# A change to a kernel

A Trainium2 kernel in Tile. Each change is traced through the code before it is run; then its result is given, and at the end why.

## The inputs

From the reference program:

~~~python
kernel_name = 'mk_decoder_preln_d1_seqx_r4_4b78f9'
~~~

The reference program's inputs, by name, type and shape:

~~~text
x: float32 [4, 512, 512]
ctx_1024: float32 [4, 512, 256]
L0_attn_w_qkv: float32 [1536, 512]
L0_attn_w_out: float32 [512, 512]
L0_attn_b_out: float32 [512]
L0_xattn_Wq: float32 [128, 256]
L0_xattn_bq: float32 [128]
L0_xattn_Wk: float32 [128, 256]
L0_xattn_bk: float32 [128]
L0_ffn_Wg: float32 [8, 512, 512]
L0_ffn_Wu: float32 [8, 512, 512]
L0_ffn_Wd: float32 [8, 512, 512]
L0_ffn_Ga: float32 [2, 512, 64]
L0_ffn_Gb: float32 [2, 64, 512]
L0_ffn_Ua: float32 [2, 512, 64]
L0_ffn_Ub: float32 [2, 64, 512]
L0_ffn_Da: float32 [2, 512, 64]
L0_ffn_Db: float32 [2, 64, 512]
L0_ffn_Wr: float32 [512, 8]
L0_ffn_temperature: float32 [1]
~~~

## The kernel

This version passes the check below. Parts that the changes do not touch are left out, as marked.

~~~python
import math
from contextlib import ExitStack
import concourse.bass as bass
import concourse.tile as tile
from concourse import mybir
from concourse.bass import ds, ts
from concourse.masks import make_identity
from concourse._compat import with_exitstack
F32 = mybir.dt.float32
F32R = mybir.dt.float32r
F16 = mybir.dt.float16
BF16 = mybir.dt.bfloat16
I32 = mybir.dt.int32
U32 = mybir.dt.uint32
AF = mybir.ActivationFunctionType
ALU = mybir.AluOpType
AX = mybir.AxisListType
PSUM = bass.MemoryType.PSUM
DRAM = bass.MemoryType.DRAM
XN_ACT = True
MAX_DEBT = 2000.0
LEAD = 14
X_FIRST = True
LOAD = 6
PITCH = (1900.0, 1900.0, 1900.0, 1700.0)
LEAST_PITCH = 1300.0
NORMED = 6000.0
EVICTED = 1500.0
LAG = 4
VM_BUFS = 8
MID = "mid"
WSP = 24
MERGE = 2
PIN_W = True
PIN_U = True
LATE = 26
LATE2 = 32
LATE_PL = (3,)
PBUFS = 5
P32BUFS = 3
WARM = 32
SPLIT_AFTER = 6
CROSS = ((0,), (1,), (2,), (3,))
ORDER = [2, 3, 4, 5, 6, 7, 0, 1]
PAIRS_AT = {1: 4, 4: 6, 7: 0}
PLAN_AT = 4
LOAD_AT = 8
WORK_AT = 11
GATHERS = 3
P = 128
TILES = 16
FIRST = 3
SECOND = 2
JOBS = 1
VT = 2 * TILES
TABLE = {
# ... lines 57 to 66 left out
EPS = 1e-5
GOLDEN_CENTER = 1.0 / math.e
GOLDEN_LOWER = 0.5 - math.log(4.0 / 3.0)
GOLDEN_UPPER = 0.5
# ... lines 71 to 96 left out
):
    nc = tc.nc
    B, S, D = x.shape
    C = ctxT.shape[1]
    E = Wg.shape[0]
    NL, R, _ = GaT.shape
    NT = S // P
    ND = D // P
    NC = C // P
    NB = S // P
    HD = 32
    H = D // HD
    HG = P // HD
    VW = 2 * HD + 1
    SCALE = 1.0 / math.sqrt(HD)
    const = ctx.enter_context(tc.tile_pool(name="const", bufs=1))
    dram = ctx.enter_context(tc.tile_pool(name="dram", bufs=1, space=DRAM))
    xin = x.rearrange("b (i p) d -> b p i d", p=P)
    xout = out.rearrange("b (i p) d -> b p i d", p=P)
    rows_d = dram.tile([B * S, D + E], F32, name="rows_d")
    aT_d = [dram.tile([P, 2, NT, S], F32R, name=f"aT_d{b}") for b in range(B)]
    w_d = [dram.tile([P, 2, D], F32R, name=f"w_d{n}") for n in range(4 * ND)]
    def dma(dst, src):
        dst, src = (t.bitcast(F32) if t.dtype == F32R else t for t in (dst, src))
        return nc.sync.dma_start(dst, src)
    def split_hi(dst, src):
        return nc.scalar.copy(dst, src)
    def split_lo(dst, src, hi):
        nc.vector.tensor_tensor(dst, src, hi.bitcast(F32), ALU.subtract)
    clock = [0.0]
    def spend(moving):
        n = math.prod(moving.shape[1:])
        least = 25.0 if mybir.dt.size(moving.dtype) == 2 else 107.0
        passes = 2 if moving.dtype == F32 else 1
        clock[0] += passes * max(least, n / 2.4)
    def matmul(pm, stationary, moving, start, stop):
        got = nc.tensor.matmul(pm, stationary, moving, start=start, stop=stop)
        if pin:
            tc.keep_in_program_order(got)
            pin.clear()
        spend(moving)
    def transpose(pt, src, unit):
        nc.tensor.transpose(pt, src, unit)
        clock[0] += 54.0 * (1 if src.dtype == F32R else 2)
    waits = [True]
    pin = []
    def pause(ns):
        if waits[0]:
            yield clock[0] + ns
    def mm3(pm, stat, mov, chunks):
        for c in chunks:
            sh, sl = stat(c)
            mh, ml = mov(c)
            matmul(pm, sh, mh, start=(c == chunks[0]), stop=False)
            matmul(pm, sh, ml, start=False, stop=False)
            matmul(pm, sl, mh, start=False, stop=(c == chunks[-1]))
            if c != chunks[-1]:
                yield MID
    def run(steps):
        for _ in steps:
            pass
    ident = const.tile([P, P], F32, name="ident")
    make_identity(nc, ident)
    identr = const.tile([P, P], F32R, name="identr")
    nc.vector.tensor_copy(identr, ident)
    mhalf = const.tile([P, 1], F32, name="mhalf")
    nc.gpsimd.memset(mhalf, -0.5)
    before = const.tile([P, E, E], F32, name="before")
# ... lines 165 to 167 left out
    bq_sb = const.tile([P, 1], F32, name="bq_sb")
    bk_sb = const.tile([P, 1], F32, name="bk_sb")
    bo_sb = const.tile([P, D], F32, name="bo_sb")
    wr_raw = const.tile([P, ND, E], F32, name="wr_raw")
    itemp = const.tile([P, 1], F32, name="itemp")
    def constants():
        dma(bq_sb, bq)
        dma(bk_sb, bk)
        dma(bo_sb, b_out.to_broadcast([P, D]))
        dma(wr_raw, Wr.rearrange("(c p) e -> p c e", p=P))
        dma(itemp, temperature.to_broadcast([P, 1]))
        nc.vector.reciprocal(itemp, itemp)
    chosen = const.tile([P, E, B * NT], BF16, name="chosen")
    nc.gpsimd.memset(chosen, 0.0)
    warm = const.tile([P, 512], BF16, name="warm")
    nc.vector.memset(warm, 0.0)
    tails = ctx.enter_context(ExitStack())
    xrp = tails.enter_context(tc.tile_pool(name="xrp", bufs=1, side="right"))
    half = tails.enter_context(tc.tile_pool(name="half", bufs=2, side="right"))
    tiles = tails.enter_context(tc.tile_pool(name="tiles", bufs=4, side="right"))
    wo = tails.enter_context(tc.tile_pool(name="wo", bufs=4, side="right"))
    work = tails.enter_context(tc.tile_pool(name="work", bufs=3, side="right"))
    stat = tails.enter_context(tc.tile_pool(name="stat", bufs=4, side="right"))
    rt = tails.enter_context(tc.tile_pool(name="rt", bufs=1, side="right"))
    ps_m = tails.enter_context(tc.tile_pool(name="ps_m", bufs=2, space=PSUM, side="right"))
    def pm_tile(name):
        return ps_m.tile([P, 512], F32, tag="pm", name=f"pm_{name}")
    def pair(name, pool):
        return tuple(pool.tile([P, 4, 512], F32R, tag="half", name=f"{name}_{w}") for w in "hl")
    def raw_tile(name):
        return work.tile([P, 512], F32, tag="raw", name=name)
    pm = pm_tile("warm")
    for _ in range(WARM):
        nc.tensor.matmul(pm, warm[:, 0:P], warm, start=True, stop=True)
    xr = {}
    def normed(rows, name):
        n = len(rows)
        def new(shape, tag):
            return stat.tile([P, NT, *shape], F32, tag=tag, name=f"{tag}{name}")[:, 0:n]
        st = new([6], "bn")
        mv = new([2], "mv")
        for k, (src, _) in enumerate(rows):
# ... lines 210 to 219 left out
        for k, (src, dst) in enumerate(rows):
            scale, bias = t[:, k : k + 1], nm[:, k : k + 1]
            if k % 4 < 2:
                nc.scalar.activation(dst, src, AF.Identity, bias=bias, scale=scale)
            else:
                nc.vector.tensor_scalar(dst, src, scale, bias, ALU.mult, ALU.add)
    def transposed(src, hi, lo, name, chunks=range(ND), psum=pm_tile):
        n = len(chunks)
        pt = psum(f"t{name}")[:, 0 : n * P].rearrange("p (c k) -> p c k", c=n)
        for k, c in enumerate(chunks):
            transpose(pt[:, k, :], src[:, ts(c, P)], ident)
        split_hi(hi, pt)
        split_lo(lo, pt, hi)
    def transposed_tile(src, name):
        t = tiles.tile([P, 2, ND, P], F32R, tag="tile", name=name)
        transposed(src, t[:, 0], t[:, 1], name)
        return t
    def idle(count):
        for _ in range(count):
            yield None
    def router(b, logits):
        def new(shape, name):
            return rt.tile([P, *shape], F32, tag=name, name=f"{name}_{b}")
        def per_token(a):
            return a.unsqueeze(2).to_broadcast([P, NT, E])
# ... lines 245 to 286 left out
        def normalise(w, name):
            total = new([NT], name)
            nc.vector.tensor_reduce(total, w, AX.X, ALU.add)
            nc.vector.tensor_scalar(total, total, 1e-8, None, ALU.max)
            nc.vector.reciprocal(total, total)
            nc.vector.tensor_tensor(w, w, per_token(total), ALU.mult)
# ... lines 293 to 298 left out
        dma(rows_d[ds(b * S, S), D : D + E].rearrange("(i p) e -> p i e", p=P), wz)
    current_tails = set()
    projected = set()
    def tail(b):
        shared = {"routed": 0}
        current_tails.update(range(NT))
        split = (range(ND),) if b < B - 1 else (range(ND - 1), range(ND - 1, ND))
        def load():
            shared["logits"] = rt.tile([P, NT, E], F32, tag="logits", name=f"logits_{b}")
            xr[b] = xrp.tile([P, NT, D], F32, tag="xr", name=f"xr{b}")
            tc.keep_in_program_order(dma(xr[b], xin[b]))
            for i in range(NT):
                nc.gpsimd.tensor_tensor(xr[b][:, i, :], xr[b][:, i, :], bo_sb, ALU.add)
            w = [wo.tile([P, 2, D], F32R, tag="wo", name=f"wo{c}_{b}") for c in range(ND)]
# ... lines 313 to 319 left out
            for i in range(NT):
                shared["o", i] = tiles.tile([P, 2, ND, P], F32R, tag="tile", name=f"oT_{b}_{i}")
        def turn(i, chunks):
            o, t = os_[b][:, i, :, :].rearrange("p h d -> p (h d)"), shared["o", i]
            hi, lo = (t[:, k, ds(chunks[0], len(chunks)), :] for k in range(2))
            transposed(o, hi, lo, f"o_{b}_{i}_{chunks[0]}", chunks)
        def product(i, t, mov, chunks, name):
            row = xr[b][:, i, :]
            pm = pm_tile(name)
            yield from mm3(pm, lambda c: (t[:, 0, c, :], t[:, 1, c, :]), mov, chunks)
            nc.vector.tensor_tensor(row, row, pm, ALU.add)
        def project(i, chunks):
            w, t = shared["w"], shared["o", i]
            yield from product(
                i, t, lambda c: (w[c][:, 0, :], w[c][:, 1, :]), chunks, f"po_{b}_{i}_{chunks[0]}"
            )
        def most():
            load()
            yield from pause(EVICTED)
            for i in range(NT):
                turn(i, split[0])
                yield
            for i in range(NT):
                yield from project(i, split[0])
                yield
            shared["most"] = True
        def begin():
            if len(split) == 1:
                load()
                yield from pause(EVICTED)
            for i in range(NT):
                turn(i, split[-1])
                shared[i] = True
                yield
        def chain(i):
            while i not in shared:
                yield clock[0] + 300.0
            aT = shared["aT"]
            row = xr[b][:, i, :]
            def norm(name):
                xn = raw_tile(f"xn{name}")
                normed([(row, xn)], name)
                return xn
            yield from pause(EVICTED)
            yield from project(i, split[-1])
            projected.add(i)
            if not waits[0]:
                yield
            xn = norm(f"x_{b}_{i}")
            if waits[0]:
                yield
            yield from pause(NORMED)
            t = transposed_tile(xn, f"x_{b}_{i}")
            yield
            yield from pause(EVICTED)
            yield from product(
                i, t, lambda c: (aT[0][:, c, :], aT[1][:, c, :]), range(ND), f"px_{b}_{i}"
            )
            dma(xout[b, :, i, :], row)
            if not waits[0]:
                yield
            xn = norm(f"f_{b}_{i}")
            dma(rows_d[ds((b * NT + i) * P, P), 0:D], xn)
            if waits[0]:
                yield
            yield from pause(NORMED)
            pt = pm_tile(f"tf_{b}_{i}")
            for c in range(ND):
                transpose(pt[:, ts(c, P)], xn[:, ts(c, P)], ident)
            xt = work.tile([P, D], F32, tag="xt", name=f"xtf_{b}_{i}", bufs=2)
            nc.scalar.copy(xt, pt)
            yield
            yield from pause(EVICTED)
            pm = pm_tile(f"lg_{b}_{i}")
            for c in range(ND):
# ... lines 395 to 403 left out
            if shared["routed"] == NT:
                with tc.high_priority() if b == B - 1 else ExitStack():
                    router(b, shared["logits"])
            current_tails.discard(i)
            yield
        rest = [begin()] + [chain(i) for i in range(NT)]
        return rest if len(split) == 1 else (most(), rest)
    flat = out.rearrange("b s d -> (b s) d")
    ident_of = const.tile([P, E, FIRST + SECOND], I32, name="ident_of")
    held = const.tile([P, E], F32, name="held")
    def slot_tables(pool, name):
        whole = pool.tile([P, sum(TABLE.values())], F32, name=f"tables{name}")
        dma(whole, tables_in)
        tb, at = {}, 0
        for k, n in TABLE.items():
            tb[k] = whole[:, at : at + n]
            at += n
        counting = pool.tile([P, 4 * P], BF16, name=f"counting{name}")
        nc.vector.tensor_copy(counting, whole[:, 0 : 4 * P])
        for n, k in enumerate(list(TABLE)[0:4]):
            tb[k] = counting[:, ts(n, P)]
        return tb
    class Slots:
        def __init__(self, pool, psum, tb, name):
            self.pool, self.psum, self.tb, self.name = pool, psum, tb, name
        def new(self, shape, dtype, tag, bufs=1):
            self.number = getattr(self, "number", 0) + 1
            return self.pool.tile(
                [P, *shape], dtype, tag=tag, name=f"{tag}{self.name}_{self.number}", bufs=bufs
            )
        def counts(self):
            new, tb = self.new, self.tb
            pm = self.psum(f"counts{self.name}")
            matmul(
                pm[:, 0:P],
                chosen.rearrange("p e a -> p (e a)"),
                tb["upto"],
                start=True,
                stop=True,
            )
            total = new([P], BF16, "total")
# ... lines 445 to 447 left out
            yield
            yield from pause(EVICTED)
            pm = self.psum(f"bases{self.name}")
            matmul(pm[:, 0:P], total, tb["upto_tile"], start=True, stop=True)
            matmul(
                pm[:, P : P + 1], tb["before_tile"], total[:, 0:1], start=True, stop=True
            )
            matmul(pm[:, P + 1 : P + 2], tb["same"], total[:, 0:1], start=True, stop=True)
            ends = self.ends = new([E, VT + 1], F32, "ends")
            nc.gpsimd.memset(ends[:, :, 0:1], -1.0)
# ... lines 458 to 477 left out
            yield
        def part(self, k0, n, first=None):
            new = self.new
            slot = self.slot = new([n, E], F32, "slot")
            col = self.tb["slot"][:, ds(k0, n)].unsqueeze(2).to_broadcast([P, n, E])
            if first is None:
                nc.vector.tensor_copy(slot, col)
            else:
# ... lines 486 to 524 left out
            )
        def experts(self, e, at):
            new, slot = self.new, self.slot
            n = len(self.hots)
# ... lines 529 to 563 left out
            )
    def first_lists(pool):
        s = Slots(pool, pm_tile, slot_tables(pool, "1"), "1")
        yield from s.counts()
        yield from s.part(0, FIRST)
        nc.vector.tensor_scalar(held, s.count, float(FIRST * P), None, ALU.min)
        for e in range(0, E, 2):
            yield from s.experts(e, 0)
    order = ORDER
    pools, taken, mids = {}, {}, {}
    merged = [dram.tile([NL * D, D], F32, name=f"merged{k}") for k in range(3)]
    parts = (range(FIRST), range(FIRST, FIRST + SECOND))
    def turned_tile(name):
        return ps_x.tile([P, 512], F32, tag="pt", name=name)
    def gather(idx, name, pool, rows=B * S):
        g = pool.tile([P, D + E], F32R, tag="g", name=f"g{name}", bufs=GATHERS)
        nc.gpsimd.indirect_dma_start(
            g.bitcast(F32)[:, :],
            None,
            rows_d[0:rows, :],
            bass.IndirectOffsetOnAxis(ap=idx.bitcast(U32), axis=0),
        )
        return g
    def scatter(idx, y):
        nc.gpsimd.indirect_dma_start(
            flat[:, :],
            bass.IndirectOffsetOnAxis(ap=idx.bitcast(U32), axis=0),
            y[:, :],
            None,
            compute_op=ALU.add,
        )
    def merge(e, k):
        raw = pools["job"].tile([P, ND, D], F32, tag="wraw", name=f"mraw{e}_{k}")
        dma(raw, (Wg, Wu, Wd)[k][e].rearrange("(c p) f -> p c f", p=P))
        a, bb = ((GaT, Gb), (UaT, Ub), (DaT, Db))[k]
        def low(tag, dtype):
            return pools["low"].tile([P, 2, D], dtype, tag=tag, name=f"{tag}{e}_{k}", bufs=1)
# ... lines 601 to 607 left out
        st = pools["low"].tile([P, D], F32R, tag="lst", name=f"lst{e}_{k}", bufs=1)
# ... lines 609 to 611 left out
        for c in range(ND):
            pl = ps_o.tile([P, D], F32, tag="po", name=f"lr_{e}_{k}_{c}")
# ... lines 614 to 617 left out
    def load_expert(e, visit=""):
        pieces = {}
        raws = []
        for k, all_ in enumerate(merged if e < NL else (Wg, Wu, Wd)):
            src = all_[ds(e * D, D), :] if e < NL else all_[e]
            raw = wraw.tile([P, ND, D], F32, tag="wraw", name=f"wraw{e}{visit}_{k}")
            dma(raw, src.rearrange("(c p) f -> p c f", p=P))
            raws.append(raw)
        for k, f in [(k, f) for f in range(ND) for k in range(2)] + [(2, f) for f in range(ND)]:
            hi = wsp.tile([P, D], F32R, tag="w", name=f"wh{e}{visit}_{k}_{f}")
            lo = wsp.tile([P, D], F32R, tag="w", name=f"wl{e}{visit}_{k}_{f}")
            if k < 2:
                src = raws[k][:, :, ts(f, P)]
                hi3, lo3 = (t.rearrange("p (c f) -> p c f", c=ND) for t in (hi, lo))
            else:
                src, hi3, lo3 = raws[k][:, f, :], hi, lo
            got = split_hi(hi3, src)
            if PIN_W and e == order[1] and (k, f) == (0, 0):
                tc.keep_in_program_order(got)
            split_lo(lo3, src, hi3)
            pieces[k, f] = (hi3, lo3)
        return pieces
    def rows_in(e, h):
        n = len(parts[h])
        xt = [
            pools[h].tile([P, ND, n * P], F32R, tag=f"xt{w}", name=f"xt{w}_{e}_{h}", bufs=1)
            for w in "hl"
        ]
        scales = []
        for i, k in enumerate(parts[h]):
            g = gather(ident_of[:, e, k : k + 1], f"_{e}_{k}", pools[h], (B - 1 + h) * S)
            pt = turned_tile(f"xt_{e}_{k}")
            for c in range(ND):
                transpose(pt.bitcast(F32R)[:, ts(c, P)], g[:, ts(c, P)], identr)
            pt3 = pt.rearrange("p (c k) -> p c k", c=ND)
            hi, lo = (t[:, :, ts(i, P)] for t in xt)
            split_hi(hi, pt3)
            split_lo(lo, pt3, hi)
            wcol = pools[0].tile([P, 1], F32, tag="wcol", name=f"wcol_{e}_{k}", bufs=12)
            nc.gpsimd.tensor_copy(wcol, g.bitcast(F32)[:, D + e : D + e + 1])
            scales.append(wcol)
            yield
        taken[e, h] = xt, scales
    def up(e, h, w):
        n = len(parts[h]) * P
        xt = taken[e, h][0]
        mid = mids[e, h] = []
        for f in range(ND):
            pg = ps_g.tile([P, S], F32, tag="pg", name=f"pg_{e}_{h}_{f}")[:, 0:n]
            pu = ps_g.tile([P, S], F32, tag="pu", name=f"pu_{e}_{h}_{f}")[:, 0:n]
            for k, p in ((0, pg), (1, pu)):
                hi, lo = w[k, f]
                yield from mm3(
                    p,
                    lambda c: (hi[:, c, :], lo[:, c, :]),
                    lambda c: (xt[0][:, c, :], xt[1][:, c, :]),
                    range(ND),
                )
                yield
            sg = pools[0].tile([P, n], F32, tag="sg", name=f"sg_{e}_{h}_{f}", bufs=3)
            nc.scalar.activation(sg, pg, AF.Silu)
            nc.vector.tensor_tensor(sg, sg, pu, ALU.mult)
            hi, lo = (
                pools[h].tile([P, n], F32R, tag="mid", name=f"mid{w_}_{e}_{h}_{f}", bufs=2 * ND)
                for w_ in "hl"
            )
            split_hi(hi, sg)
            split_lo(lo, sg, hi)
            mid.append((hi, lo))
    def down(e, h, w):
        mid, scales = mids[e, h], taken[e, h][1]
        for i, k in enumerate(parts[h]):
            po = ps_o.tile([P, D], F32, tag="po", name=f"pd_{e}_{k}")
            run(mm3(
                po,
                lambda f: (mid[f][0][:, ts(i, P)], mid[f][1][:, ts(i, P)]),
                lambda f: w[2, f],
                range(ND),
            ))
            y = pools[1].tile([P, D], F32, tag="y", name=f"y_{e}_{k}", bufs=4)
            nc.scalar.activation(y, po, AF.Copy, scale=scales[i])
            scatter(ident_of[:, e, k : k + 1], y)
    class Jobs:
        def __init__(self, pool, lists):
            new = lambda shape, name, dtype=F32: pool.tile([P, *shape], dtype, name=f"jobs_{name}")
# ... lines 703 to 730 left out
        def plan(self, number, small, psum):
            lists, tb = self.lists, self.lists.tb
            names = iter(range(1000))
            def new(shape, dtype=F32):
                n = next(names)
                return small.tile([P, *shape], dtype, tag=f"job{n}", name=f"job{n}_{len(made)}")
# ... lines 737 to 798 left out
            nc.vector.tensor_scalar(row_f, tb["slot"][:, 0:ND], e, None, ALU.add)
# ... lines 800 to 813 left out
        def load(self, ks, pool):
            row = self.state[2]
            for k in ks:
                w = (Wg, Wu, Wd)[k]
                raw = pool.tile([P, ND, D], F32, tag="wraw", name=f"job_w{k}_{len(made)}")
# ... lines 819 to 834 left out
            def turned(src, name):
                pt = psum(f"job_{name}_{len(made)}")
                for c in range(ND):
                    transpose(pt[:, ts(c, P)], src[:, ts(c, P)], ident)
                t = new([D])
                nc.scalar.copy(t, pt)
                return t
            def product(t, k):
                pm = psum(f"job_p{k}_{len(made)}")
                for c in range(ND):
                    matmul(
                        pm, t[:, ts(c, P)], self.raws[k][:, c, :], start=(c == 0), stop=(c == ND - 1)
                    )
                return pm
# ... lines 849 to 856 left out
    fill = []
    ready = {}
    current = []
    def step():
# ... lines 861 to 878 left out
        return False
    def steps_while(condition):
        while condition():
            if not step():
                clock[0] += 100.0
    os_ = {}
    done = set()
    last_tail = []
    with ExitStack() as s1:
        att = s1.enter_context(tc.tile_pool(name="att", bufs=1))
        aw = s1.enter_context(tc.tile_pool(name="aw", bufs=2))
        ast = s1.enter_context(tc.tile_pool(name="ast", bufs=3))
        proj = s1.enter_context(ExitStack())
        xap = proj.enter_context(tc.tile_pool(name="xap", bufs=2))
        wp = proj.enter_context(tc.tile_pool(name="wp", bufs=4))
        ps_s = s1.enter_context(tc.tile_pool(name="ps_s", bufs=2, space=PSUM))
        ps_t = s1.enter_context(tc.tile_pool(name="ps_t", bufs=2, space=PSUM))
        ps_v = s1.enter_context(tc.tile_pool(name="ps_v", bufs=2, space=PSUM))
        RING = 4
        qst = [att.tile([P, 2, S], F32R, name=f"qst{n}") for n in range(RING)]
        kst = [att.tile([P, 2, S], F32R, name=f"kst{n}") for n in range(RING)]
        maxes = [att.tile([P, NT, 2, HD], F32R, name=f"maxes{n}") for n in range(2)]
        for n in range(2):
            nc.gpsimd.memset(maxes[n].bitcast(F32), 0.0)
        block = att.tile([2 * NB, NB], F32, name="block")
# ... lines 904 to 912 left out
        xTa, scr, vm = {}, {}, {}
        def weight(b, n, tag="w"):
            w = wp.tile([P, 2, D], F32R, tag="w", name=f"w{n}_{b}")
            if b > 0:
                dma(w, w_d[n])
                return w
            hi, lo = w[:, 0, :], w[:, 1, :]
            if n < 2 * ND:
                g, k = n // 2, n % 2
                if n in (2, 3):
                    raw = tiles.tile([P, D], F32, tag="tile", name=f"wraw{n}")
                else:
                    raw = raw_tile(f"wraw{n}")
                src = w_qkvT[:, ds(k * D + g * P, P)].rearrange("(c p) f -> p c f", p=P)
                dma(raw.rearrange("p (c f) -> p c f", c=ND), src)
                split_hi(hi, raw)
                if n < 4:
                    nc.gpsimd.tensor_tensor(lo, raw, hi.bitcast(F32), ALU.subtract)
                else:
                    split_lo(lo, raw, hi)
            elif n < 3 * ND:
                raw = raw_tile(f"wraw{n}")
                nc.vector.tensor_tensor(raw, wv_raw[:, n - 2 * ND, :], scale["row"], ALU.mult)
                split_hi(hi, raw)
                nc.gpsimd.tensor_tensor(lo, raw, hi.bitcast(F32), ALU.subtract)
            else:
                c = n - 3 * ND
                raw = raw_tile(f"wraw{n}")
                dma(raw, w_outT[ts(c, P), :])
                inv = scale["inv"][:, c : c + 1]
                nc.scalar.activation(hi, raw, AF.Copy, scale=inv)
                nc.vector.scalar_tensor_tensor(
                    lo, raw, inv, hi.bitcast(F32), ALU.mult, ALU.subtract
                )
            dma(w_d[n], w)
            return w
        scale = {}
        wv_raw = tiles.tile([P, ND, D], F32, tag="o", name="wv_raw", bufs=1)
        def value_scales():
            dma(wv_raw, w_qkvT[:, 2 * D : 3 * D].rearrange("(c p) f -> p c f", p=P))
            ones = const.tile([P, P], F32R, name="ones")
            nc.gpsimd.memset(ones.bitcast(F32), 1.0)
            sums = ps_t.tile([P, S], F32, tag="st", name="scales")
            squares = []
            for c in range(ND):
                sq = tiles.tile([P, D], F32R, tag="tile", name=f"sq{c}")
                nc.gpsimd.tensor_tensor(sq, wv_raw[:, c, :], wv_raw[:, c, :], ALU.mult)
                squares.append(sq)
            for k in range(ND):
                for c in range(ND):
# ... lines 963 to 969 left out
            col = const.tile([P, ND], F32, name="col")
# ... lines 971 to 982 left out
            inv = const.tile([P, ND], F32, name="inv")
            nc.vector.reciprocal(inv, col)
            scale["inv"] = inv
            diag = tiles.tile([P, ND, P], F32R, tag="tile", name="diag")
            for c in range(ND):
                nc.vector.tensor_scalar(diag[:, c, :], ident, col[:, c : c + 1], None, ALU.mult)
            row = ps_t.tile([P, S], F32, tag="st", name="scale_row")
            matmul(
                row, ones, diag.rearrange("p c f -> p (c f)"), start=True, stop=True
            )
            scale["row"] = row
        def st_tile(name):
            return ps_t.tile([P, S], F32, tag="st", name=f"st_{name}")
        def input_norm(b):
            hl = xTa[b] = pair(f"xTa_{b}", xap)
            step = NT if b == 0 else 2
            for i0 in range(0, NT, step):
                turn = range(i0, i0 + step)
                if b == 0:
                    x0 = half.tile([P, NT, D], F32, tag="half", name="x0")
                    raws = {i: x0[:, i, :] for i in turn}
                else:
                    raws = {
                        i: xap.tile([P, D], F32, tag="xa", name=f"x_{b}_{i}", bufs=2) for i in turn
                    }
                for i in turn:
                    got = dma(raws[i], xin[b, :, i, :])
                    if b > 0:
                        tc.keep_in_program_order(got)
                normed([(raws[i], raws[i]) for i in turn], f"a_{b}_{i0}")
                yield from pause(NORMED)
                for i in turn:
                    transposed(
                        raws[i],
                        hl[0][:, :, ts(i, P)],
                        hl[1][:, :, ts(i, P)],
                        f"a_{b}_{i}",
                        psum=st_tile if b == 0 and i < 2 else pm_tile,
                    )
                    yield
            yield from pause(EVICTED)
        def rows(hl):
            return lambda c: (hl[0][:, c, :], hl[1][:, c, :])
        def project_qk(b, g):
            evs = []
            def keep(k, ev):
                sc = dram.tile([HG, HD, 2, S], F32R, tag="sc", name=f"sc{k}_{b}_{g}", bufs=16)
                dma(sc.rearrange("h d t n -> (h d) t n"), ev)
                scr[b, g, k] = sc
            for k in range(2):
                w = weight(b, 2 * g + k).rearrange("p t (c f) -> p t c f", c=ND)
                pm = pm_tile(f"qk{k}_{b}_{g}")
                yield from mm3(pm, lambda c: (w[:, 0, c, :], w[:, 1, c, :]), rows(xTa[b]), range(ND))
                ev = aw.tile([P, 2, S], F32R, tag="ev", name=f"ev{k}_{b}_{g}")
                split_hi(ev[:, 0, :], pm)
                split_lo(ev[:, 1, :], pm, ev[:, 0, :])
                if b == 0 and g == 0:
                    dst = (qst, kst)[k][0]
                    for h in range(2):
                        for row, part in enumerate((0, 0, 1) if k == 0 else (0, 1, 0)):
                            dma(dst[ds(row * HD, HD), h, :], ev[ds(h * HD, HD), part, :])
                evs.append(ev)
                if b > 0 or g > 0:
                    keep(k, ev)
                yield
            if b == 0 and g == 0:
                for k in range(2):
                    keep(k, evs[k])
        pairs = [(b, q) for b in range(B) for q in range(H // 2)]
        UNITS = 2 * NB
        def stack(n):
            b, q = pairs[n]
            heads = ds(q % 2 * 2, 2)
            for k, dst in ((0, qst[n % RING]), (1, kst[n % RING])):
                sc = scr[b, q // 2, k]
                for row, part in enumerate((0, 0, 1) if k == 0 else (0, 1, 0)):
                    dma(
                        dst[ds(row * HD, HD), :, :],
                        sc[heads, :, part, :].rearrange("h d n -> d h n"),
                    )
        def project_v(b):
            vm[b] = []
            w = [weight(b, 2 * ND + c) for c in range(ND)]
            for i in range(NB):
                v = att.tile([P, H, VW], F16, tag="vm", name=f"vm_{b}_{i}", bufs=VM_BUFS)
                vm[b].append(v)
                nc.gpsimd.memset(v[:, :, HD : HD + 1], 1.0)
                pm = pm_tile(f"v_{b}_{i}")
                yield from mm3(
                    pm,
                    lambda c: (xTa[b][0][:, c, ts(i, P)], xTa[b][1][:, c, ts(i, P)]),
                    lambda c: (w[c][:, 0, :], w[c][:, 1, :]),
                    range(ND),
                )
                v3 = pm.rearrange("p (h d) -> p h d", h=H)
                nc.scalar.copy(v[:, :, 0:HD], v3)
                nc.vector.tensor_tensor(v[:, :, HD + 1 : VW], v3, v[:, :, 0:HD], ALU.subtract)
                yield
            vm[b].append(None)
        exs = {}
        def score_units(n):
            q_, k_ = qst[n % RING], kst[n % RING]
            nm = ast.tile([P, NT, 2, NB], F32, tag="nm", name=f"nm_{n}")
            for h in range(2):
                for i in range(NT):
                    sp = ps_s.tile([P, S], F32, tag="s", name=f"s_{n}_{h}_{i}")
                    matmul(
                        sp,
                        q_[0 : 3 * HD, h, ts(i, P)],
                        k_[0 : 3 * HD, h, :],
                        start=True,
                        stop=True,
                    )
                    nc.vector.tensor_reduce(
                        nm[:, i, h, :],
                        sp.rearrange("p (j k) -> p j k", j=NB),
                        AX.X,
                        ALU.max,
                        negate=True,
                    )
                    if h == 1 and i == NT - 1:
                        mx = maxes[n % 2]
                        nc.vector.tensor_copy(mx[:, :, :, 0:NB], nm)
                        nc.vector.tensor_tensor(
                            mx[:, :, :, NB : 2 * NB],
                            nm,
                            mx[:, :, :, 0:NB].bitcast(F32),
                            ALU.subtract,
                        )
                        low = ast.tile([P, NT, 2], F32, tag="low", name=f"low_{n}")
                        nc.vector.tensor_reduce(low, nm, AX.X, ALU.min)
                        ex = ast.tile([P, NT, 2, NB], F32, tag="ex", name=f"ex_{n}")
                        nc.vector.tensor_tensor(
                            ex, low.unsqueeze(3).to_broadcast([P, NT, 2, NB]), nm, ALU.subtract
                        )
                        nc.scalar.activation(ex, ex, AF.Exp, scale=SCALE)
# ... lines 1119 to 1121 left out
            if n == 0:
                pt = ps_t.tile([P, S], F32, tag="st", name="mx_0").bitcast(F32R)
            else:
                pt = pm_tile(f"mx_{n}").bitcast(F32R)
            for i in range(NT):
                transpose(
                    pt[0 : 2 * HD, ts(i, P)], mx[:, i, :, :].rearrange("p h r -> p (h r)"), identr
                )
            for h in range(2):
                nc.scalar.copy(
                    q_[3 * HD : 3 * HD + 2 * NB, h, :], pt[ds(h * HD, 2 * NB), :].bitcast(F32)
                )
        def all_scores():
            late = None
            for n in range(len(pairs)):
                units = score_units(n)
                for u in range(UNITS):
                    next(units)
                    if late is not None and next(late, late) is late:
                        late = None
                    yield
                if n == 0:
                    run(units)
                else:
                    late = units
            run(late)
        def value_units():
            pend = []
            avs = {}
            def values(n, h, j, ph, pl, ow, bw):
                b, q = pairs[n]
                head = 2 * q + h
                if j % 2 == 0:
                    avs[0] = ps_v.tile(
                        [P, NT, 2, HD + 1], F32, tag="av", name=f"av_{n}_{h}_{j}"
                    )
                av = avs[0]
                v = vm[b][j][:, head, :]
                for i in range(NT):
                    o = av[:, i, j % 2, :]
                    matmul(o, ph[:, ts(i, P)], v[:, 0 : HD + 1], start=True, stop=False)
                    matmul(
                        o[:, 0:HD], ph[:, ts(i, P)], v[:, HD + 1 : VW], start=False, stop=False
                    )
                    matmul(o, pl[:, ts(i, P)], v[:, 0 : HD + 1], start=False, stop=True)
                if j % 2 == 0:
                    return
# ... lines 1169 to 1177 left out
                if j == NB - 1:
                    eng = nc.vector if n >= LATE else nc.gpsimd
                    eng.tensor_tensor(
                        ow[:, :, 0:2, :], ow[:, :, 0:2, :], ow[:, :, 2:4, :], ALU.add
# ... lines 1182 to 1184 left out
                    )
                    if h == 1 and b == B - 1:
                        done.add(q)
                    if h == 1:
                        rl = ast.tile([P, NT, 2], F32, tag="rl", name=f"rl_{n}")
# ... lines 1190 to 1195 left out
            for n, (b, q) in enumerate(pairs):
                if q == 0:
                    os_[b] = tiles.tile([P, NT, H, HD], F32, tag="o", name=f"o_{b}", bufs=1)
                q_, k_ = qst[n % RING], kst[n % RING]
                bw = ast.tile([P, NT, 2, NB], F32, tag="bw", name=f"bw_{n}")
                for h in range(2):
                    ow = aw.tile([P, NT, NB, HD], F32, tag="ow", name=f"ow_{n}_{h}")
                    for j in range(NB):
                        if len(pend) > LAG:
                            values(*pend.pop(0))
                        st = ps_t.tile([P, S], F32, tag="st", name=f"st_{n}_{h}_{j}")
                        matmul(
                            st,
                            k_[0 : 3 * HD + 2 * NB, h, ts(j, P)],
                            q_[0 : 3 * HD + 2 * NB, h, :],
                            start=True,
                            stop=True,
                        )
                        p32 = aw.tile([P, S], F32, tag="p32", name=f"p32_{n}_{h}_{j}", bufs=P32BUFS)
                        nc.scalar.activation(p32, st, AF.Exp, scale=SCALE)
                        ph = aw.tile([P, S], F16, tag="ph", name=f"ph_{n}_{h}_{j}", bufs=PBUFS)
                        nc.scalar.activation(ph, st, AF.Exp, scale=SCALE)
                        pl = aw.tile([P, S], F16, tag="pl", name=f"pl_{n}_{h}_{j}", bufs=PBUFS)
                        eng = nc.vector if n >= LATE2 and j in LATE_PL else nc.gpsimd
                        eng.tensor_tensor(pl, p32, ph, ALU.subtract)
                        pend.append((n, h, j, ph, pl, ow, bw))
                        yield
            while pend:
                values(*pend.pop(0))
        wx = att.tile([P, 2, 2, NC, P], F32R, tag="wx", name="wx")
        def cross_projections():
            for k, src in enumerate((WqT, WkT)):
                raw = raw_tile(f"wx{k}_raw")[:, 0 : NC * P].rearrange("p (c d) -> p c d", c=NC)
                dma(raw, src.rearrange("(c p) d -> p c d", p=P))
                split_hi(wx[:, k, 0], raw)
                split_lo(wx[:, k, 1], raw, wx[:, k, 0])
        def cross_weights(b):
            def hl_tile(name):
                return tiles.tile([P, 2, S], F32R, tag="tile", name=f"{name}_{b}")
            cT = [hl_tile(f"cT{c}") for c in range(NC)]
            for c in range(NC):
# ... lines 1237 to 1239 left out
                split_lo(cT[c][:, 1, :], raw, cT[c][:, 0, :])
            yield from pause(EVICTED)
            qk = [hl_tile("qx"), hl_tile("kx")]
            for k, bias in enumerate((bq_sb, bk_sb)):
                pm = pm_tile(f"qx{k}_{b}")
                yield from mm3(
                    pm,
                    lambda c: (wx[:, k, 0, c, :], wx[:, k, 1, c, :]),
                    lambda c: (cT[c][:, 0, :], cT[c][:, 1, :]),
                    range(NC),
                )
# ... lines 1251 to 1254 left out
                yield
            yield from pause(EVICTED)
            aT = pair(f"aT_{b}", half)
            ps = []
            def turn(i):
                transposed(
                    ps[i], aT[0][:, :, ts(i, P)], aT[1][:, :, ts(i, P)], f"x_{b}_{i}"
                )
            for i in range(NT):
                pm = pm_tile(f"xs_{b}_{i}")
                yield from mm3(
                    pm,
                    lambda c: (qk[0][:, 0, ts(i, P)], qk[0][:, 1, ts(i, P)]),
                    lambda c: (qk[1][:, 0, :], qk[1][:, 1, :]),
                    range(1),
                )
                nm = stat.tile([P, 1], F32, tag="xnm", name=f"xnm_{b}_{i}")
                nc.vector.tensor_reduce(nm, pm, AX.X, ALU.max, negate=True)
                ls = stat.tile([P, 1], F32, tag="xls", name=f"xls_{b}_{i}")
                p = raw_tile(f"xp_{b}_{i}")
                nc.scalar.activation(p, pm, AF.Exp, bias=nm, accum_out=ls)
                nc.vector.reciprocal(ls, ls)
                nc.vector.tensor_scalar(p, p, ls, None, ALU.mult)
                ps.append(p)
                yield
                if i > 0:
                    turn(i - 1)
                    yield
            yield from pause(EVICTED)
            turn(NT - 1)
            for w in range(2):
                dma(aT_d[b][:, w], aT[w])
            yield
        def project(b):
            yield from input_norm(b)
            for g in range(ND):
                yield from project_qk(b, g)
            yield from project_v(b)
        scores = all_scores()
        run(input_norm(0))
        run(project_qk(0, 0))
        value_scales()
        stack(1)
        scored = 0
        def score(upto):
            nonlocal scored
            while scored < upto:
                next(scores, None)
                scored += 1
        score(UNITS + 1)
        run(project_v(0))
        crossed = set()
        def cross_stream(batches):
            for b in batches:
                while current_tails:
                    yield clock[0] + 300.0
                yield from cross_weights(b)
                crossed.add(b)
        def last():
            while current_tails or B - 1 not in crossed:
                yield clock[0] + 300.0
            most, rest = tail(B - 1)
            last_tail.extend(rest)
            yield from first_lists(lists)
            while len(done) < SPLIT_AFTER:
                yield clock[0] + 300.0
            yield from most
        def rest():
            constants()
            for g in range(1, ND):
                yield from project_qk(0, g)
            cross_projections()
            yield
            for c in range(ND):
                weight(0, 3 * ND + c)
        with ExitStack():
            stacked = 2
            values = value_units()
            due = clock[0]
            for u in range(len(pairs) * UNITS):
                b = u // (H * NB)
                if u % (H * NB) == 0:
                    if b == 0:
                        fill.extend((rest(), cross_stream(CROSS[0])))
                    if b + 1 < B:
                        steps_while(lambda: len(vm.get(b, ())) <= NB)
                        fill.append(project(b + 1))
                if b > 0 and u % (H * NB) == LAG + 1:
                    steps_while(lambda: b - 1 not in crossed)
                    fill[0:0] = tail(b - 1)
                    fill.append(cross_stream(CROSS[b]))
                    if b == B - 1:
                        steps_while(lambda: len(vm.get(b, ())) <= NB)
                        proj.close()
                        lists = s1.enter_context(tc.tile_pool(name="lists", bufs=1))
                        fill.append(last())
                while stacked < len(pairs) and UNITS * stacked <= u + LEAD + LOAD:
                    m = pairs[stacked]
                    if (m[0], m[1] // 2, 1) not in scr:
                        if UNITS * stacked > u + UNITS + 3:
                            break
                        steps_while(lambda: (m[0], m[1] // 2, 1) not in scr)
                    stack(stacked)
                    stacked += 1
                if u % (H * NB) == 0:
                    steps_while(lambda: len(vm.get(b, ())) <= NB)
                due = max(due + PITCH[b], clock[0] - MAX_DEBT)
                next(values)
                if stacked < len(pairs):
                    score(min(scored + 2, u + 1 + LEAD, UNITS * stacked))
                else:
                    score(min(scored + 2, u + 1 + LEAD))
                if (u + 1) % UNITS == 0:
                    score(u + UNITS + 4)
                while clock[0] < due and step():
                    pass
                clock[0] = max(clock[0], due - PITCH[b] + LEAST_PITCH)
            run(scores)
            run(values)
            steps_while(lambda: fill)
    sl = ctx.enter_context(ExitStack())
    slp = sl.enter_context(tc.tile_pool(name="slp", bufs=1))
    s3 = ctx.enter_context(ExitStack())
    wraw = s3.enter_context(tc.tile_pool(name="wraw", bufs=2))
    wsp = s3.enter_context(tc.tile_pool(name="wsp", bufs=WSP))
    pools[0] = s3.enter_context(tc.tile_pool(name="ffn0", bufs=1))
    ps_g = s3.enter_context(tc.tile_pool(name="ps_g", bufs=2, space=PSUM))
    ps_x = s3.enter_context(tc.tile_pool(name="ps_x", bufs=2, space=PSUM))
    w = {order[0]: load_expert(order[0])}
    second = Slots(slp, turned_tile, slot_tables(slp, "2"), "2")
    def early():
        yield from rows_in(order[0], 0)
        yield from pause(NORMED)
        yield from up(order[0], 0, w[order[0]])
    waits[0] = False
    run(last_tail.pop(0))
    def stage(stream):
        while True:
            got = next(stream, stream)
            if got is not MID:
                return got is not stream
    for i in (*range(NT), *range(NT), *range(NT), *(0, 1, 0, 2, 1, 3, 2, 3)):
        stage(last_tail[i])
    for t in last_tail:
        run(t)
    run(early())
    waits[0] = True
    tails.close()
    s2 = ctx.enter_context(ExitStack())
    pools[1] = s2.enter_context(tc.tile_pool(name="ffn1", bufs=1, side="right"))
    pools["job"] = s2.enter_context(tc.tile_pool(name="job", bufs=2, side="right"))
    pools["low"] = s2.enter_context(tc.tile_pool(name="low", bufs=1, side="right"))
    ps_o = s2.enter_context(tc.tile_pool(name="ps_o", bufs=2, space=PSUM, side="right"))
    number = slp.tile([P, 1], F32, name="number")
    assert JOBS == 1
    units = [(order[0], 0)] + [(e, h) for e in order[1:] for h in range(2)] + [(order[0], 1)]
    w[order[1]] = load_expert(order[1])
    run(rows_in(*units[1]))
    if PIN_U:
        pin.append(True)
    for n in range(1, len(units)):
        e, h = units[n]
        run(up(e, h, w[e]))
        if n == 1:
            down(*units[0], w[order[0]])
            with tc.high_priority():
                run(second.counts())
                run(second.part(0, SECOND, held))
                run(second.experts(order[0], FIRST))
        if n == PLAN_AT:
            jobs = Jobs(slp, second)
            nc.gpsimd.memset(number, 0.0)
# ... lines 1427 to 1432 left out
        if n in PAIRS_AT:
            run(second.experts(PAIRS_AT[n], FIRST))
        if n + 1 < len(units):
            run(rows_in(*units[n + 1]))
        if n > 1:
            down(*units[n - 1], w[units[n - 1][0]])
        if MERGE <= n <= MERGE + NL * 3:
            if n > MERGE:
                run(merging)
            if n < MERGE + NL * 3:
                merging = merge((n - MERGE) // 3, (n - MERGE) % 3)
                next(merging)
        if n + 2 < len(units) and units[n + 2][0] != units[n + 1][0]:
            w[units[n + 2][0]] = load_expert(units[n + 2][0], "" if n + 3 < len(units) else "again")
    down(*units[-1], w[units[-1][0]])
    s2.close()
    s3.close()
    count = nc.values_load(jobs.count[0:1, :], min_val=0, max_val=E * TILES)
    with tc.If(count > JOBS):
        with ExitStack() as s4:
            jp = s4.enter_context(tc.tile_pool(name="jobs", bufs=2))
            ps_j = s4.enter_context(tc.tile_pool(name="ps_j", bufs=4, space=PSUM))
            nc.vector.memset(number, float(JOBS))
            with tc.For_i(JOBS, count, 1):
                jobs.plan(
                    number, jp, lambda name: ps_j.tile([P, 512], F32, tag="job", name=name)
# ... lines 1459 to 1462 left out
_OUTS = [((4, 512, 512), "float32")]
# ... lines 1464 to 1466 left out
    same = e[:, None] == e[None, :]
# ... lines 1468 to 1479 left out
def kernel(**inputs):
# ... lines 1481 to 1485 left out
    def turned(name):
        return _np.swapaxes(_np.asarray(inputs[name]), -1, -2)
    def plain(name):
        return _np.asarray(inputs[name])
# ... lines 1490 to 1511 left out
    }
    nc = _bacc.Bacc("TRN2", target_bir_lowering=False, num_devices=1)
    arrays, args = {}, []
    for name, value in laid_out.items():
        a = _np.ascontiguousarray(value)
        arrays[f"in_{name}_dram"] = a
        args.append(
            nc.dram_tensor(
# ... lines 1520 to 1522 left out
    for i, (shape, dtype) in enumerate(_OUTS):
        dt = _mybir.dt.from_np(_np.dtype(dtype))
        args.append(nc.dram_tensor(f"out_{i}_dram", shape, dt, kind="ExternalOutput").ap())
    with _tile.TileContext(nc, schedule_with_timeline_sim=True) as tc:
        tile_decoder_layer(tc, *args)
    r = _run(nc, [arrays], core_ids=[0])
    got = tuple(r.results[0][f"out_{i}_dram"] for i in range(len(_OUTS)))
    return got[0]
~~~

## The check

Each version is built for the chip and then run in the instruction-level simulator with its race detector on. The run must end, and the outputs must be finite and agree with the reference within bounds. A version can fail by a data race, a semaphore race, a deadlock, NaN or inf, wrong values, a read of memory that it has not written, or a refusal by the build. The simulator fills memory that was never written with NaN and refuses most reads of bytes that still belong to an earlier tile. Tile gives a tile its slot at its first write; tiles of one tag take their slots in the order in which the code first writes them, while other ready work may be reordered; a deadlock over slots is found when the kernel is built. The race detector takes semaphore waits and drains, with what follows from them, as order. Queue order serves between TensorE's matmuls and transposes, except in the row-tile case below; on another engine it does not order a compute instruction's write after an earlier compute instruction's read, whatever the distance. It also counts as data races, when nothing orders them, two engines on one PSUM bank and 32-partition quadrant, reads included; two matmuls from different row tiles of one tiling mode into one bank and quadrant; and two Pool instructions in which different Q7 cores both read or both write the same 16 partitions, the cores being counted from each operand's start partition. A wait on an engine's compute instruction covers its earlier compute instructions. Most reads of SBUF or PSUM bytes last written under another tensor's name are refused, padding included.

## Change 1, to the kernel above

~~~diff
--- before.py
+++ after.py
@@ -39,6 +39,10 @@
 PBUFS = 5
 P32BUFS = 3
 WARM = 32
+NORM_AT = -60
+PARTS_AT = ((0, -48), (None, -36), (1, -30), (2, -14), (3, 2))
+PROJECTED = 24
+TAIL_AFTER = 1
 SPLIT_AFTER = 6
 CROSS = ((0,), (1,), (2,), (3,))
 ORDER = [2, 3, 4, 5, 6, 7, 0, 1]
@@ -1285,11 +1289,19 @@
             for w in range(2):
                 dma(aT_d[b][:, w], aT[w])
             yield
-        def project(b):
-            yield from input_norm(b)
-            for g in range(ND):
-                yield from project_qk(b, g)
-            yield from project_v(b)
+        unit = [0]
+        hurry = [False]
+        def projections():
+            def until(at):
+                while unit[0] < at and not hurry[0]:
+                    yield clock[0] + 300.0
+            for b in range(1, B):
+                start = b * H * NB
+                yield from until(start + NORM_AT)
+                yield from input_norm(b)
+                for part, at in PARTS_AT:
+                    yield from until(start + at)
+                    yield from project_v(b) if part is None else project_qk(b, part)
         scores = all_scores()
         run(input_norm(0))
         run(project_qk(0, 0))
@@ -1327,24 +1339,27 @@
             yield
             for c in range(ND):
                 weight(0, 3 * ND + c)
+        def hurried(condition):
+            hurry[0] = True
+            steps_while(condition)
+            hurry[0] = False
         with ExitStack():
             stacked = 2
             values = value_units()
             due = clock[0]
             for u in range(len(pairs) * UNITS):
                 b = u // (H * NB)
+                unit[0] = u
                 if u % (H * NB) == 0:
                     if b == 0:
                         fill.extend((rest(), cross_stream(CROSS[0])))
-                    if b + 1 < B:
-                        steps_while(lambda: len(vm.get(b, ())) <= NB)
-                        fill.append(project(b + 1))
+                        fill.insert(0, projections())
                 if b > 0 and u % (H * NB) == LAG + 1:
                     steps_while(lambda: b - 1 not in crossed)
-                    fill[0:0] = tail(b - 1)
+                    fill[TAIL_AFTER:TAIL_AFTER] = tail(b - 1)
                     fill.append(cross_stream(CROSS[b]))
-                    if b == B - 1:
-                        steps_while(lambda: len(vm.get(b, ())) <= NB)
+                if b == B - 1 and u % (H * NB) == PROJECTED:
+                        hurried(lambda: (b, ND - 1, 1) not in scr or len(vm.get(b, ())) <= NB)
                         proj.close()
                         lists = s1.enter_context(tc.tile_pool(name="lists", bufs=1))
                         fill.append(last())
@@ -1353,11 +1368,11 @@
                     if (m[0], m[1] // 2, 1) not in scr:
                         if UNITS * stacked > u + UNITS + 3:
                             break
-                        steps_while(lambda: (m[0], m[1] // 2, 1) not in scr)
+                        hurried(lambda: (m[0], m[1] // 2, 1) not in scr)
                     stack(stacked)
                     stacked += 1
                 if u % (H * NB) == 0:
-                    steps_while(lambda: len(vm.get(b, ())) <= NB)
+                    hurried(lambda: len(vm.get(b, ())) <= NB)
                 due = max(due + PITCH[b], clock[0] - MAX_DEBT)
                 next(values)
                 if stacked < len(pairs):
~~~

### Trace

Step 1. The diff in order.
- Constants: `NORM_AT`, `PARTS_AT`, `PROJECTED`, `TAIL_AFTER`; no memory.
- `project(b)`, which was one stream per batch, becomes one stream `projections()` for batches 1 to 3. It is gated on `unit[0]` and released by `hurry[0]`; V now comes after group 0. It touches `xap` ("half", "xa"), `wp` "w", `aw` "ev", DRAM "sc", `att` "vm" and PSUM "pm".
- `hurried` wraps `steps_while`.
- In the main loop, `projections()` is inserted at position 0 of `fill` at u = 0, `tail(b-1)` goes in at index 1, and `proj.close()` moves from u%64 = 5 to 24 of batch 3.
- Three waits become `hurried`: for `scr`, for `vm`, and the one ahead of `proj.close()`, now for both.

Step 2. Sizes. The output is (4, 512, 512), so B = 4, NT = NB = ND = 4, H = 16, `H * NB` = 64 and UNITS = 8. There are 32 pairs and 256 units. `fill.insert(0, projections())` is indented under `if b == 0`, so it runs once. Batch 1 has start = 64: norm from unit 4, group 0 from 16, V from 28, group 1 from 34, group 2 from 50, group 3 from 66.

Step 3. Are the saved weights written before batch 1 reads them? `weight(b>0, n)` does `dma(w, w_d[n])`. w_d[0..1] come from `run(project_qk(0, 0))` and w_d[8..11] from `run(project_v(0))`, both before the loop. w_d[2..7] come from `rest()`. The stack loop forces group 1 of batch 0 by u = 5 (16 > u + 11 becomes false), group 2 by u = 21 and group 3 by u = 37. Without hurry, the batch 1 reads at 34, 50 and 66 come later than units 5, 21 and 37. With hurry, `until` is open, and the order depends on the choice made in `step`, which is left out. This stays possible only.

Step 4. "vm" has 8 buffers, four per batch. V of batch 2 opens at unit 128 - 36 = 92 and takes batch 0's slots. The last values of batch 0 are emitted near unit 63 + 5. A hurry for `vm` of batch 1 at u = 64 stops once its list has five entries. The slots suffice.

Step 5. "sc" has `bufs=16`, with eight tiles per batch. The `stack` reads of batch 0 are all emitted before u = 64, ahead of group 0 of batch 2 (unit 80 on). This closes.

Step 6. `wp` "w" has 4 buffers. `project_v` holds four and `project_qk` one at a time. In `rest()` each weight is written and then used by its own matmuls. `project_v(1)` takes its four without a yield between them, and its readers follow in the same stream. A "w" tile of `rest()` requested meanwhile waits for one of these, so first-write order matters there. This is a tight place but secondary.

Step 7. xTa. `hl = xTa[b] = pair(f"xTa_{b}", xap)` takes two tiles of tag "half", and `xap` has bufs=2. So exactly one batch's pair fits. xTa_1 cannot be written before every reader of xTa_0 is finished, including readers that come later in the code. Who reads xTa_0? `project_qk(0, 0)` and `project_v(0)` ran already, but `project_qk(0, g)` for g = 1, 2, 3 sits in `rest()`, through `rows(xTa[b])`. Before the change, `project(1)` was appended behind `rest()`, whose projection groups have no pause. Now the batch 1 stream stands in front.

Step 8. How far is `rest()` when xTa_1 is first written? One group is 2 x 12 matmuls of N = 512, each spending 213 ns, about 5100 ns. Three groups are about 15,400 ns. Per unit the pitch is 1900. The main stream spends 213 on `st`, up to 426 on two scores and, from the sixth unit, about 316 on values (4 x 3 small matmuls).
- Units 0 to 4: 9500 ns less roughly 2500 to 3200, so fill gets at most about 7000. Group 1 is done and group 2 has begun.
- Unit 4: `until(4)` opens, input_norm(1) loads rows 0 and 1, normalises, then `pause(NORMED)` yields clock + 6000, a little over three units.
- Unit 5: the forced wait asks only for group 1, which is met or soon met.
- Units 5 to 8: fill gets roughly 1000 to 1200 per unit, about 4000 more.
The total is near 11,000 ns even if `rest()` gets every spare slot. Group 2 is about finished, while group 3 has 5100 ns to go, with its forcing only at u = 37.

Step 9. Does the input_norm stream then run? It heads `fill` and its pause has ended. The body of `step` is left out; `fill[0:0]`, the insert at 0 and the `clock[0] + ...` yields point to the first ready stream being taken. A rotating choice would also run it well before unit 37. Only a rule that starves the head of the list until `rest()` ends would save it.

Step 10. What follows. For i = 0, `transposed(raws[0], hl[0]..., psum=pm_tile)` (b is 1, so not `st_tile`) writes a "pm" tile. Then `split_hi(hi, pt)` is the first write of xTa_1_h, which needs a slot of "half". Both slots are held by xTa_0 until group 3's matmuls. For i = 1 the second "pm" tile is written the same way. `ps_m` has bufs=2, so both slots are held by transposes whose evacuation waits on xTa_1.

Step 11. Group 3 of batch 0 calls `pm_tile("qk0_0_3")`. That tile is first written after the two transposes' tiles in tag order, and needs one of them released. Their release needs the copy into xTa_1, the copy needs xTa_0 released, and that release needs group 3's matmuls. The cycle is closed: pm, then xTa_1, then xTa_0, then pm. Reordering other ready work cannot break it, since each tag's first-write order is fixed.

Step 12. Could xTa_1's slot be granted early instead, leaving wrong data? Slot allocation waits for a release that depends on all accessors, so a race or stale read is not what appears. The build's slot search stops.

Step 13. Later batches. norm(2) opens at 68 inside the same sequential stream, after group 3 of batch 1, so xTa_1's readers precede it. The fault is confined to batch 1, where `rest()` is a separate stream.

Step 14. `proj.close()` at u = 216. `hurried` demands scr[3,3,1] and a full `vm[3]`. The last statement of `projections()` after that is only a yield, so no `xap` or `wp` tile is taken after closing. `last()` is appended after `lists` exists. `tail` at index 1 only changes priority.

Step 15. Weighing. The strongest finding is the slot cycle between `xap` "half" and `ps_m` "pm" around units 7 to 9. The hurry-time read of w_d before its write is only possible. No race or numerical fault shows in the printed lines. The forecast is a deadlock over slots found at build. The doubt is the unprinted `step`.

Verdict before the run: it deadlocks (chance of passing: 17 in 100).

### Result

The version deadlocked.

~~~text
DeadlockException: Deadlock detected!
Tile vm_2_0_4140 (needed by I-4141, InstMemset from kernel.py::1073) is waiting for a slot of tag 'vm' of pool 'att' (bufs=8); all of that tag's slots are held by vm_0_0_453, vm_0_1_470, vm_0_2_487, vm_0_3_504, vm_1_0_1722, vm_1_1_1763, vm_1_2_1858, vm_1_3_1932.
Tile xTa_1_h_749 (needed by I-937, InstTensorCopy from kernel.py::127) is waiting for a slot of tag 'half' of pool 'xap' (bufs=2); all of that tag's slots are held by xTa_0_h_218, xTa_0_l_219.
Tile pm_qk1_0_3_999 (needed by I-1000, InstMatmult from kernel.py::137) is waiting for a slot of tag 'pm' of pool 'ps_m' (bufs=2); all of that tag's slots are held by pm_ta_1_0_932, pm_ta_1_1_963.
Tile w9_1_1716 (needed by I-1717, InstDMACopy from kernel.py::125) is waiting for a slot of tag 'w' of pool 'wp' (bufs=4); all of that tag's slots are held by w0_1_1233, w1_1_1310, w7_0_993, w8_1_1714.
Tile wo0_1_5937 (needed by I-5941, InstDMACopy from kernel.py::125) is waiting for a slot of tag 'wo' of pool 'wo' (bufs=4); all of that tag's slots are held by wo0_0_3132, wo1_0_3133, wo2_0_3134, wo3_0_3135.
Tile ex_5_1895 (needed by I-1896, InstTensorTensor from kernel.py::1119) is waiting for a slot of tag 'ex' of pool 'ast' (bufs=3); all of that tag's slots are held by ex_2_889, ex_3_1270, ex_4_1600.
If the tiles on a line above must be live at the same time, raise bufs= for their tag or give some of them another tag.
  line 1541, in kernel: with _tile.TileContext(nc, schedule_with_timeline_sim=True) as tc:
~~~

## Trying a fix

Steps 7 to 11 found it: xTa_1_h_749 lacks a "half" slot held by xTa_0, its waiting copy leaves pm_ta_1_0_932 and pm_ta_1_1_963 in both "pm" slots, and pm_qk1_0_3_999 waits behind them. Normalisation of a batch must wait until the previous batch's last projection is emitted.

~~~diff
--- before.py
+++ after.py
@@ -1299,4 +1299,6 @@
                 start = b * H * NB
                 yield from until(start + NORM_AT)
+                while (b - 1, ND - 1, 1) not in scr:
+                    yield clock[0] + 300.0
                 yield from input_norm(b)
                 for part, at in PARTS_AT:
~~~

The key (0, 3, 1) enters scr after group 3's matmuls, so every reader of xTa_0 and every write of w_d[2..7] precedes batch 1. The gate ignores hurry, yet rest() can still advance. Group 3 is forced by unit 37 and pair 8 by unit 53, so batch 1 has room. The remaining risk is a second slot cycle around units 64 to 77, where the tail now stands behind projections; it seems smaller than the fault removed. Chance of passing: 77 in 100.

The patched version passed the check.

The run confirms that holding batch 1's normalisation behind group 3 of batch 0 removes the deadlock, and the feared second slot cycle did not appear; the patched version was not run on a chip. The patch cures the fault. "Normalisation of a batch must wait" is too strong: of batch 1's work, it is the transposes into "pm" and the first write of `xTa_1` that follows them that stand in the cycle. The gate thus also holds back batch 1's loads and normalisation, past the unit that `NORM_AT` names, until group 3 is emitted. That `rest()` still advances rested on the left-out body of `step`.

## Why change 1 failed

The first-write order comes from the check's statement and the holders from the message: tiles of one tag get slots in the order of their first writes, and a slot stays held until all accessors of its tile finish. Before the change, `fill.append(project(b + 1))` put batch 1 behind `rest()`, so the last readers of `xTa_0` came ahead of the first write of `xTa_1`; that `step` kept this order is likely, its body being left out.

On a chip. The build stops while the instructions are being ordered, so no program exists and nothing reaches a chip.

The trace in hindsight. Steps 7, 10 and 11 decided it, and the cause is the real one.

Step 11 is false in "Group 3 of batch 0 calls `pm_tile("qk0_0_3")`" as the blocked tile: the message names `pm_qk1_0_3`, so the k = 0 half had already obtained its "pm" slot. Step 8's "group 3 has 5100 ns to go" is therefore likely too much, though the k = 1 half alone still had 12 x 213, about 2560. Its "about 316" for values is 12 x 25 = 300. Step 6 is false in "In `rest()` each weight is written and then used by its own matmuls": the last four, from `weight(0, 3 * ND + c)`, are only saved to `w_d`.

Steps 8 and 9 leaned on a guess about `step`; the result settles that batch 1's transposes got ahead of the second half of group 3. The doubt in step 3 over `w_d` is answered by the numbers in the message: `w7_0_993`, the last weight of `rest()` for the groups, comes before `w8_1_1714`, and batch 1 takes its groups 1 to 3 only after V. In the patched version the wait on `scr` puts the weights of those groups ahead of all of batch 1.

To carry over. When a stream is moved ahead of another in a hand-built issue order, check for each pool sized for one generation (here `xap` "half", `bufs=2`) whether the old tiles' last readers are issued before the new tiles' first write; if they are not, check whether those readers need anything, such as a slot of a second tag, that the new stream holds while it waits.
